# A change to a kernel

A Trainium2 kernel in raw Bass. Each change is traced through the code before it is run; then its result is given, and at the end why.

## The inputs

The reference program's inputs, by name, type and shape:

~~~text
x: float32 [6250, 64]
src: int32 [200000]
dst: int32 [200000]
edge_attr_8: float32 [200000, 8]
edge_attr_9: float32 [200000, 9]
L0_gnn_W_in: float32 [64, 64]
L0_gnn_b_in: float32 [64]
L0_gnn_W_l: float32 [3, 64, 128]
L0_gnn_b_l: float32 [3, 64]
L0_gnn_gamma_l: float32 [3, 64]
L0_gnn_beta_l: float32 [3, 64]
L1_gnn_W1: float32 [81, 128]
L1_gnn_b1: float32 [128]
L1_gnn_W2: float32 [128, 128]
L1_gnn_b2: float32 [128]
L1_gnn_W3: float32 [128, 64]
L1_gnn_b3: float32 [64]
L1_gnn_U1: float32 [128, 128]
L1_gnn_ub1: float32 [128]
L1_gnn_ln1_g: float32 [128]
L1_gnn_ln1_b: float32 [128]
L1_gnn_U2: float32 [128, 64]
L1_gnn_ub2: float32 [64]
L1_gnn_ln2_g: float32 [64]
L1_gnn_ln2_b: float32 [64]
L1_gnn_G: float32 [128, 64]
L1_gnn_gb: float32 [64]
~~~

## The kernel

This version passes the check below. Parts that the changes do not touch are left out, as marked.

~~~python
from contextlib import ExitStack
import concourse.bass as bass
from concourse import mybir
F32 = mybir.dt.float32
BF16 = mybir.dt.bfloat16
FP16 = mybir.dt.float16
I32 = mybir.dt.int32
U32 = mybir.dt.uint32
ALU = mybir.AluOpType
ACT = mybir.ActivationFunctionType
AX = mybir.AxisListType
P = 128
N_NODES, D, HID = 6250, 64, 128
N_EDGES, N_ATTR, LAYERS = 200000, 17, 3
J = -(-N_NODES // P)
NPAD = P * J
GT = 7
NG = J // GT
TB = 4
BE = TB * P
SLOTS = 4
BODY = SLOTS * BE
NB = -(-N_EDGES // BODY)
EPAD = NB * BODY
ET = EPAD // P
WD = 8
NW = NPAD // WD
WB = P // WD
WT = 3
WE = WT * P
GE = 32
EROWS = EPAD // GE - P // GE + 1
WG = 7
WQ = NW // WG
WCOLS = WD * J
WSLOTS = 4
QUAD = WSLOTS * WT
QUADS = WB // WSLOTS
RING = 4
BODIES = J // RING
PARTS = 3
MAX_WINDOW = WE - GE + 1
MAX_RANGE = 40.0
NORM_MAX = 8.0
LN_EPS = 1e-5
SUM_EPS = 1e-30
BIG = 1e30
DMA = 16
W_COLS, _at = {}, 0
for _name, _rows, _cols in [("w_l", 2 * D, LAYERS * D), ("w_in", D, D), ("W1x", D, HID), ("W1e", N_ATTR, HID),
                            ("W2", HID, HID), ("W3", HID, D), ("U1", 2 * D, HID), ("U2", HID, D), ("G", 2 * D, D),
                            ("b2", HID, 1), ("ln1_g", HID, 1), ("ln1_b", HID, 1)]:
    W_COLS[_name] = (_at, _rows, _cols)
    _at += _cols
W_TOTAL = _at
# ... lines 56 to 61 left out
V_TOTAL = _at
def build(nc, x_in, dst_in, prev_in, first_in, src_in, srcl_in, attr_in, w_in, v_in, out):
    with ExitStack() as ctx:
        def sb(name, shape, dt=F32):
            return ctx.enter_context(nc.sbuf_tensor(name, shape, dt))
        def sem(name):
            return ctx.enter_context(nc.semaphore(name))
        h_tab = nc.dram_tensor("h_tab", (NPAD, D), F32).ap()
        p_tab = nc.dram_tensor("p_tab", (NPAD, HID), F32).ap()
        scan_rows = nc.dram_tensor("scan_rows", (EPAD, P), F32).ap()
        drop_d = nc.dram_tensor("drop_d", (1, EPAD + BODY), F32).ap()
        keep_d = nc.dram_tensor("keep_d", (1, EPAD + BODY), F32).ap()
        edge_d = nc.dram_tensor("edge_d", (EPAD // GE, GE), I32).ap()
        edge_w = nc.dram_tensor("edge_w", (EROWS, P), I32).ap()
        count_d = nc.dram_tensor("count_d", (J, P, J * P), FP16).ap()
# ... lines 77 to 80 left out
        ones = sb("ones", [P, P])
# ... lines 82 to 92 left out
        stage = sb("stage", [P, 2, GT, P])
# ... lines 94 to 101 left out
        iota_w, iota_s = sb("iota_w", [P, WCOLS], FP16), sb("iota_s", [P, P, QUAD], BF16)
# ... lines 103 to 109 left out
        def carve(at, n, parts=P):
            return arena[0:parts, at:at + n]
# ... lines 112 to 122 left out
        NE = WG * WE
        win_edges = carve(16416, NE, WQ).bitcast(I32)
        iota_i = carve(16416 + NE, WCOLS).bitcast(I32)
        win_rows, win_end_rows = (carve(at, WG * P, WQ).bitcast(I32).rearrange("p (c e) -> p c e", c=WG)
                                  for at in (16416, 16416 + NE + WCOLS))
        win_upto = carve(0, WG * P, WQ).rearrange("p (c e) -> p c e", c=WG)
        key_a, key_b = carve(0, NE, WQ), carve(NE, NE, WQ)
        BLK = J * P
        blocks = carve(0, RING * BLK // 2).bitcast(FP16).rearrange("p (r a d) -> p r a d", r=RING, a=J)
        at = RING * BLK // 2
        keyT_a = carve(at, WT * NW).rearrange("p (i w) -> p i w", i=WT)
        keyT_b = carve(at + WT * NW, WT * NW // 2).bitcast(BF16).rearrange("p (w i) -> p w i", i=WT)
        hot_a = carve(at + 2 * WT * NW, WSLOTS * WT * WCOLS // 2).bitcast(BF16)\
            .rearrange("p (s i c) -> p s i c", s=WSLOTS, i=WT)
        hot_b = carve(at + 2 * WT * NW + WSLOTS * WT * WCOLS // 2, QUAD * P // 2).bitcast(BF16)\
            .rearrange("p (c n) -> p c n", n=QUAD), \
            carve(at + WT * NW + WT * NW // 2, QUAD * P // 2).bitcast(BF16).rearrange("p (c n) -> p c n", n=QUAD)
        first_parts = carve(2 * BLK // 2, J * PARTS * D // 2).bitcast(BF16).rearrange("p (a c) -> p a c", a=J)
        parts = carve(at, J * PARTS * D // 2).bitcast(BF16).rearrange("p (a c) -> p a c", a=J)
        ps = ctx.enter_context(nc.psum_tensor("ps", [P, 8, 512], F32))
        xT = [ps[:, k, :] for k in range(SLOTS)]
        back = [ps[:, SLOTS + k, :] for k in range(SLOTS)]
        def W(name):
            a, r, c = W_COLS[name]
            return weights[0:r, a:a + c]
        def V(name, a=0, n=None):
            s, c = V_COLS[name]
            return rowvec[:, s + a:s + a + (c if n is None else n)]
        dst_tiles = dst_in.rearrange("o (t e) -> (o t) e", e=P)
        loaded = sem("loaded")
        consts = sem("consts")
        ids_ready = sem("ids_ready")
        setup = sem("setup")
        masks_ready, masks_stored = sem("masks_ready"), sem("masks_stored")
        tile_known, tile_fetched = sem("tile_known"), sem("tile_fetched")
        end_known, start_summed, ends_known = (sem(n) for n in ("end_known", "start_summed", "ends_known"))
        pack_ready, pack_stored = sem("pack_ready"), sem("pack_stored")
        rows_stored = sem("rows_stored")
        edges_loaded = sem("edges_loaded")
        win_tile_known, win_fetched = sem("win_tile_known"), sem("win_fetched")
        win_end_known, win_end_fetched = sem("win_end_known"), sem("win_end_fetched")
        gate_scaled = sem("gate_scaled")
        nodes_ready, nodes_searched, degrees_ready = sem("nodes_ready"), sem("nodes_searched"), sem("degrees_ready")
        node_tiles = sem("node_tiles")
        gran_known, gran_fetched = sem("gran_known"), sem("gran_fetched")
        ext_ready, ext_turned, diag_ready, ext_spread, way_known = (sem(n) for n in (
            "ext_ready", "ext_turned", "diag_ready", "ext_spread", "way_known"))
        keys_ready, keys_turned, keys_copied = sem("keys_ready"), sem("keys_turned"), sem("keys_copied")
        hot_ready, win_counted, block_part, block_free, bank_free = (sem(n) for n in (
            "hot_ready", "win_counted", "block_part", "block_free", "bank_free"))
        src_hot_ready = sem("src_hot_ready")
        block_stored = [sem(f"block_stored{r}") for r in range(2)]
        block_loaded = [sem(f"block_loaded{r}") for r in range(RING)]
        exp_in, exp_done, parts_ready, block_used, sums_read = (sem(n) for n in (
            "exp_in", "exp_done", "parts_ready", "block_used", "sums_read"))
        floored, ln_done = sem("floored"), sem("ln_done")
        h_ready, h_stored, p_ready, p_stored = (sem(n) for n in ("h_ready", "h_stored", "p_ready", "p_stored"))
        x_ready, y_ready, y_stored = sem("x_ready"), sem("y_ready"), sem("y_stored")
        attr_loaded = [sem(f"attr_loaded{k}") for k in range(SLOTS)]
        class PassSems:
            def __init__(self, tag):
                self.idx_ready = sem(tag + "idx_ready")
                self.xt_done = sem(tag + "xt_done")
                self.scan_done = sem(tag + "scan_done")
                self.scan_carried = sem(tag + "scan_carried")
                self.back_done = sem(tag + "back_done")
                self.out_ready = sem(tag + "out_ready")
                self.out_free = sem(tag + "out_free")
                self.ends_fetched = sem(tag + "ends_fetched")
                self.gathered = [sem(f"{tag}gathered{k}") for k in range(SLOTS)]
                self.mask_loaded = [sem(f"{tag}mask_loaded{k}") for k in range(SLOTS)]
                self.stored = [sem(f"{tag}stored{k}") for k in range(SLOTS)]
        class LayerPassSems(PassSems):
            def __init__(self, tag):
                super().__init__(tag)
                self.top_done = sem(tag + "top_done")
                self.diff_done = sem(tag + "diff_done")
                self.fall_done = sem(tag + "fall_done")
                self.shift_done = sem(tag + "shift_done")
                self.decay_done = sem(tag + "decay_done")
                self.term_done = sem(tag + "term_done")
                self.top_carried = sem(tag + "top_carried")
        class MessagePassSems(PassSems):
            def __init__(self, tag):
                super().__init__(tag)
                self.silu1_done = sem(tag + "silu1_done")
                self.w2_done = sem(tag + "w2_done")
                self.silu2_done = sem(tag + "silu2_done")
        node_staged, node_turned, node_copied, node_product, node_used = (sem(n) for n in (
            "node_staged", "node_turned", "node_copied", "node_product", "node_used"))
        G_IN, G_LAYER = 0, NG
        G_TABLE, G_SUM, G_UPDATE, G_OUT = (NG * (1 + LAYERS + n) for n in range(4))
# ... lines 215 to 217 left out
        NORM_IN, NORM_L, NORM_P, NORM_U, NORM_O = 1, 2, 2 + LAYERS, 3 + LAYERS, 4 + LAYERS
# ... lines 219 to 221 left out
        LOADS = 5
        @block.sync
        def _(sp):
# ... lines 225 to 236 left out
            sp.wait_ge(pack_stored, DMA)
            sp.dma_start(edge_w, bass.AP(edge_d.tensor, 0, [[GE, EROWS], [1, P]])).then_inc(rows_stored, DMA)
            sp.wait_ge(masks_ready, 2)
            for m, t in ((drop_d, drop_l), (keep_d, keep_l)):
# ... lines 241 to 244 left out
            def store_h():
                sp.dma_start(h_tab.rearrange("(j p) d -> p j d", p=P), hbuf[:, :, :])\
                  .then_inc(h_stored, DMA)
            def store_rows(e, c, i):
                for k in range(SLOTS):
                    sp.wait_ge(e.out_ready, SLOTS * c + k + 1 + SLOTS)
                    sp.dma_start(scan_rows[bass.ds(i * BODY + k * BE, BE), :].rearrange("(t p) f -> p t f", p=P),
                                 outrow[:, k, :, :]).then_inc(e.stored[k], DMA)
                for k in range(SLOTS):
                    sp.wait_ge(e.stored[k], DMA * (c + 1))
                sp.sem_inc(e.out_free, 1)
            def by_edges():
                for k in range(SLOTS):
                    sp.dma_start(segmask[0:D, k, :], drop_d[:, k * BE:(k + 1) * BE].partition_broadcast(D))\
                      .then_inc(e0.mask_loaded[k], DMA)
                sp.wait_ge(h_ready, 1)
                store_h()
                with sp.Fori(0, LAYERS) as l:
                    with sp.Fori(0, NB) as i:
                        c = l * NB + i
                        for k in range(SLOTS):
                            sp.wait_ge(e0.fall_done, SLOTS * c + k + 1)
                            sp.dma_start(segmask[0:D, k, :],
                                         drop_d[:, bass.ds((i + 1) * BODY + k * BE, BE)].partition_broadcast(D))\
                              .then_inc(e0.mask_loaded[k], DMA)
                        store_rows(e0, c, i)
                    sp.wait_ge(h_ready, l + 2)
                    store_h()
                for k in range(SLOTS):
                    sp.wait_ge(e0.mask_loaded[k], DMA * (LAYERS * NB + 1))
            def by_counts():
                def store_block(j, r, n):
                    sp.wait_ge(block_part, (WB // 2) * (j + 1))
                    sp.dma_start(count_d[bass.ds(j, 1), :, :].rearrange("o p c -> (o p) c"),
                                 blocks[:, r, :, :].rearrange("p a d -> p (a d)")).then_inc(block_stored[r], DMA)
                    sp.wait_ge(block_stored[r], DMA * n)
                    sp.sem_inc(block_free, 1)
# ... lines 282 to 285 left out
                def load_block(l, j, r):
                    sp.wait_ge(block_used, l * J + j + 1)
                    sp.dma_start(blocks[:, r, :, :].rearrange("p a d -> p (a d)"),
                                 count_d[bass.ds(j, 1), :, :].rearrange("o p c -> (o p) c"))\
                      .then_inc(block_loaded[r], DMA)
# ... lines 291 to 330 left out
        def _(pool):
            for t in (ident, neg_ident, shift, wrap):
                pool.memset(t[:, :], 0.0).then_inc(consts, 1)
            pool.memset(ones[:, :], 1.0).then_inc(consts, 1)
            pool.iota(end_idx[:, :], [[P, J]], base=0, channel_multiplier=1).then_inc(ids_ready, 1)
            pool.iota(win_no[:, :], [[WQ, WG]], base=0, channel_multiplier=1).then_inc(ids_ready, 1)
            pool.iota(step_i[:, :], [[P // GE, WT]], base=0, channel_multiplier=0).then_inc(ids_ready, 1)
            pool.iota(iota_i[:, :], [[1, WCOLS]], base=0, channel_multiplier=0).then_inc(ids_ready, 1)
            pool.wait_ge(consts, 5)
            for t, fill, base, pattern in ((ident, 1.0, 0, [[-1, P]]), (neg_ident, -1.0, 0, [[-1, D]]),
# ... lines 341 to 362 left out
            for j in range(J):
                pool.indirect_dma_start(wide[:, j, :].bitcast(I32), None, dst_tiles,
                                        bass.IndirectOffsetOnAxis(ap=end_idx[:, j:j + 1].bitcast(U32), axis=0))\
                    .then_inc(tile_fetched, DMA)
            pool.wait_ge(gran_fetched, WG * WT * DMA)
            pool.wait_ge(tile_fetched, J * DMA)
            def gather(e, c, i, table, width):
                for k in range(SLOTS):
                    pool.wait_ge(e.xt_done, SLOTS * c + k + 1)
                    pool.tensor_copy(idx[:, k, :], src_all[:, bass.ds(i * (SLOTS * TB) + k * TB, TB)])\
                        .then_inc(e.idx_ready, 1)
                    pool.wait_ge(e.idx_ready, SLOTS * c + k + 1)
                    pool.sem_inc(alone["pool"], 1)
                    for t in range(TB):
                        pool.indirect_dma_start(rows[:, k, t, 0:width], None, table,
                                                bass.IndirectOffsetOnAxis(ap=idx[:, k, t:t + 1].bitcast(U32), axis=0))\
                            .then_inc(e.gathered[k], DMA)
            def fetch_ends(e):
                for j in range(J):
                    pool.indirect_dma_start(ends[:, j, :], None, scan_rows,
                                            bass.IndirectOffsetOnAxis(ap=end_idx[:, j:j + 1].bitcast(U32), axis=0))\
                        .then_inc(e.ends_fetched, DMA)
# ... lines 385 to 411 left out
            gain, bias = (V(n).unsqueeze(1).to_broadcast([P, J, D]) for n in ("ln2_g", "ln2_b"))
            pool.tensor_tensor(hbuf[:, :, :], ybuf[:, :, :], bias, ALU.mult).then_inc(gate_scaled, 1)
            pool.wait_ge(gate_scaled, 1)
            pool.tensor_tensor(ybuf[:, :, :], ybuf[:, :, :], gain, ALU.mult).then_inc(gate_scaled, 1)
            pool.tensor_tensor(hbuf[:, :, :], hbuf[:, :, :], xres[:, :, :], ALU.add).then_inc(gate_scaled, 1)
        @block.tensor
        def _(pe):
            def turn(n, s, width):
                pe.wait_ge(node_staged, n + 1)
                pe.wait_ge(node_copied, n + 1)
                pe.sem_inc(alone["pe"], 1)
                for t in range(GT):
                    last = pe.transpose(ps[0:width, 2 * s + t // TB, (t % TB) * P:(t % TB + 1) * P],
                                        stage[:, s, t, 0:width], ident[:, :])
                last.then_inc(node_turned, 1)
            def multiply(n, s, width, products, slots):
                pe.wait_ge(node_copied, n + 3)
                pe.wait_ge(node_used, n + 3 - slots)
                bank = 4 + 2 * s if slots == 2 else 4
                for w, cols in products:
                    per = 512 // cols
                    for t in range(GT):
                        last = pe.matmul(ps[:, bank + t // per, (t % per) * cols:(t % per + 1) * cols],
                                         stageT[0:width, s, t * P:(t + 1) * P], w, start=True, stop=True)
                    bank += 2
                last.then_inc(node_product, 1)
            def node_phase(n0, width, products, slots=2):
                turn(n0, 0, width)
                with pe.Fori(0, NG // 2) as i:
                    for s in range(2):
                        turn(n0 + 2 * i + s + 1, 1 - s, width)
                        multiply(n0 + 2 * i + s, s, width, products, slots)
                multiply(n0 + NG - 1, 0, width, products, slots)
# ... lines 445 to 451 left out
            def node_starts():
                pe.wait_ge(end_known, 1)
                pe.matmul(ps[:, 2, 0:J], shift[:, :], end_f[:, :], start=True, stop=False, skip_group_check=True)
                pe.matmul(ps[:, 2, 1:J], wrap[:, :], end_f[:, 0:J - 1], start=False, stop=True, skip_group_check=True)\
                  .then_inc(start_summed, 1)
            node_phase(G_IN, D, [(W("w_in"), D)])
            pe.wait_ge(ext_ready, 1)
            pe.transpose(ps[:, 0, 0:P], extreme[:, :], ident[:, :]).then_inc(ext_turned, 1)
            pe.wait_ge(diag_ready, 2)
            pe.matmul(ps[:, 1, 0:P], ones[:, :], diag[:, :], start=True, stop=True).then_inc(ext_spread, 1)
            pe.matmul(ps[:, 2, 0:1], ones[:, :], peak[:, 3:4], start=True, stop=True).then_inc(ext_spread, 1)
            def layer_product(l):
                node_phase(l * NG + G_LAYER, 2 * D, [(weights[:, bass.ds(l * D + W_COLS["w_l"][0], D)], D)])
            def by_edges():
                node_starts()
                pe.wait_ge(degrees_ready, 3)
                with pe.Fori(0, LAYERS) as l:
                    with pe.Fori(0, NB) as i:
                        c = l * NB + i
                        b = c * SLOTS
                        for k in range(SLOTS):
                            pe.wait_ge(e0.gathered[k], TB * DMA * (c + 1))
                            pe.wait_ge(e0.term_done, b + k + 1)
                            for t in range(TB):
                                last = pe.matmul(xT[k][0:D, t * P:(t + 1) * P], rows[:, k, t, 0:D], ident[:, :],
                                                 start=(t == 0), stop=(t == TB - 1), skip_group_check=True)
                            last.then_inc(e0.xt_done, 1)
                        for k in range(SLOTS):
                            pe.wait_ge(e0.top_done, b + k + 1)
                            pe.sem_inc(alone["pe"], 1)
                            pe.matmul(xT[k][0:D, :], neg_ident[:, :], top[:, k * BE + 1:(k + 1) * BE + 1],
                                      start=False, stop=True, skip_group_check=True).then_inc(e0.shift_done, 1)
                        for k in range(SLOTS):
                            pe.wait_ge(e0.scan_done, b + k + 1 + SLOTS)
                            pe.wait_ge(e0.out_ready, b + k + 1)
                            pe.sem_inc(alone["pe"], 1)
                            for t in range(TB):
                                o = k * BE + t * P + 1
                                pe.transpose(back[k][:, t * P:t * P + D], top[:, o:o + P], ident[0:D, 0:D])
                                last = pe.transpose(back[k][:, t * P + D:(t + 1) * P], scan[0:D, o:o + P], ident[0:D, 0:D])
                            last.then_inc(e0.back_done, 1)
                    layer_product(l)
            def by_counts():
                pe.wait_ge(keys_ready, 2)
                for n, (key, i) in enumerate((key, i) for key in (key_a, key_b) for i in range(WT)):
                    if n >= 2:
                        pe.wait_ge(keys_copied, 2 * (n - 1))
                    for g in range(WG):
                        last = pe.transpose(ps[:, 2 * (n % 2) + g // 4, (g % 4) * WQ:(g % 4 + 1) * WQ],
                                            key[:, g * WE + i * P:g * WE + (i + 1) * P], ident[0:WQ, 0:WQ])
                    last.then_inc(keys_turned, 1)
                def block_sums(j, r, rhs, a0=0, a1=J):
                    for a in range(a0, a1):
                        last = pe.matmul(ps[:, r % 2, 0:PARTS * D], blocks[:, r, a, :], rhs[:, a, :],
                                         start=(a == 0), stop=(a == J - 1), skip_group_check=True)
                    if a1 == J:
                        last.then_inc(block_used, 1)
                def count_windows(j, q):
                    pe.wait_ge(src_hot_ready, QUADS * j + q + 1)
                    for s in range(WSLOTS):
                        w = WB * j + WSLOTS * q + s
                        if s % 2 == 0:
                            pe.wait_ge(bank_free, (WB // 2) * j + (WSLOTS // 2) * q + s // 2 + 1)
                        pe.wait_ge(hot_ready, WT * (w + 1))
                        for i in range(WT):
                            last = pe.matmul(ps[:, 4 + s, 0:WCOLS], hot_b[q % 2][:, :, s * WT + i], hot_a[:, s, i, :],
                                             start=(i == 0), stop=(i == WT - 1))
                        last.then_inc(win_counted, 1)
                def first_sums_ready(j):
                    pe.wait_ge(block_part, (WB // 2) * (j + 1))
                    pe.wait_ge(sums_read, j + 1)
                def later_sums(l, j, r, n):
                    pe.wait_ge(sums_read, l * J + j + 1)
                    pe.wait_ge(block_loaded[r], DMA * n)
                    block_sums(j, r, parts)
                pe.sem_inc(block_used, RING)
                pe.sem_inc(win_counted, WSLOTS)
                for q in range(QUADS):
                    count_windows(0, q)
                pe.wait_ge(parts_ready, PARTS)
                with pe.Fori(0, J // 2) as i:
                    for r in range(2):
                        j = 2 * i + r
                        for q in range(QUADS):
                            count_windows(j + 1, q)
                            if q == 0:
                                first_sums_ready(j)
                            if q < QUADS - 1:
                                block_sums(j, r, first_parts, q * J // (QUADS - 1), (q + 1) * J // (QUADS - 1))
                first_sums_ready(J - 1)
                block_sums(J - 1, 0, first_parts)
# ... lines 543 to 560 left out
            with pe.Fori(0, NB) as i:
                b = i * SLOTS
                for k in range(SLOTS):
# ... lines 564 to 567 left out
                    for t in range(TB):
                        last = pe.matmul(xT[k][:, t * P:(t + 1) * P], rows[:, k, t, :], ident[:, :],
                                         start=False, stop=(t == TB - 1), skip_group_check=True)
                    last.then_inc(e1.xt_done, 1)
                for k in range(SLOTS):
                    pe.wait_ge(e1.silu1_done, b + k + 1)
                    pe.matmul(xT[k], W("W2"), bufA[:, k, :], start=True, stop=True).then_inc(e1.w2_done, 1)
                for k in range(SLOTS):
                    pe.wait_ge(e1.scan_done, b + k + 1 + SLOTS)
                    pe.wait_ge(e1.out_ready, b + k + 1)
                    for t in range(TB):
                        o = k * BE + t * P + 1
                        last = pe.transpose(back[k][:, t * P:(t + 1) * P], scan[:, o:o + P], ident[:, :])
                    last.then_inc(e1.back_done, 1)
            node_phase(G_SUM, HID, [(W("W3"), D)])
            node_phase(G_UPDATE, 2 * D, [(W("U1"), HID), (W("G"), D)], slots=1)
            node_phase(G_OUT, HID, [(W("U2"), D)])
        @block.scalar
        def _(act):
            def copy_turned(n, s, width, **func):
                act.wait_ge(node_turned, n + 1)
                act.wait_ge(node_product, n + 1)
                act.activation(stageT[0:width, s, :], ps[0:width, 2 * s:2 * s + 2, :].rearrange("p b c -> p (b c)")[:, 0:GT * P],
                               **(func or {"func": ACT.Copy})).then_inc(node_copied, 1)
            def node_phase(n0, width, **func):
                with act.Fori(0, NG // 2) as i:
                    for s in range(2):
                        copy_turned(n0 + 2 * i + s, s, width, **func)
                copy_turned(n0 + NG - 1, 0, width, **func)
            def sqrt(n):
                act.wait_ge(var_ready, n)
                act.activation(rstd[:, :], var[:, :], ACT.Sqrt).then_inc(sd_ready, 1)
            def copy_out(e, c):
                act.wait_ge(e.out_free, c + 1)
                for k in range(SLOTS):
                    act.wait_ge(e.back_done, c * SLOTS + k + 1 + SLOTS)
                    act.activation(outrow[:, k, :, :].rearrange("p t f -> p (t f)"), back[k], ACT.Copy)\
                        .then_inc(e.out_ready, 1)
# ... lines 606 to 613 left out
            def search(j):
                if j >= 4:
                    act.wait_ge(nodes_searched, j - 3)
                act.activation(junk[:, (j % 4) * ET:(j % 4 + 1) * ET], firsts, ACT.Sign, bias=after_node[:, j:j + 1],
                               accum_out=sign_sum[:, j:j + 1]).then_inc(nodes_searched, 1)
            BEFORE = 36
# ... lines 620 to 625 left out
            def layer_product(l):
                act.wait_ge(floored, l + 1)
                act.activation(ends[:, :, D:P], ends[:, :, D:P], ACT.Ln).then_inc(ln_done, 1)
                node_phase(l * NG + G_LAYER, 2 * D)
                sqrt(NORM_L + l)
            def by_edges():
                with act.Fori(0, LAYERS) as l:
                    with act.Fori(0, NB) as i:
                        c = l * NB + i
                        b = c * SLOTS
                        for k in range(SLOTS):
                            act.wait_ge(e0.fall_done, b + k + 1)
                            act.activation(bufA[0:D, k, :], bufA[0:D, k, :], ACT.Exp).then_inc(e0.decay_done, 1)
                            act.wait_ge(e0.shift_done, b + k + 1)
                            act.wait_ge(e0.scan_done, b + k + 1)
                            act.activation(bufB[0:D, k, :], xT[k][0:D, :], ACT.Exp).then_inc(e0.term_done, 1)
                        copy_out(e0, c)
                    layer_product(l)
            def by_counts():
                for n, (key, i) in enumerate((key, i) for key in (keyT_a, keyT_b.rearrange("p w i -> p i w")) for i in range(WT)):
                    act.wait_ge(keys_turned, n + 1)
                    for h, (g0, g1) in enumerate(((0, 4), (4, WG))):
                        act.activation(key[:, i, g0 * WQ:g1 * WQ], ps[:, 2 * (n % 2) + h, 0:(g1 - g0) * WQ], ACT.Copy)\
                            .then_inc(keys_copied, 1)
                act.sem_inc(block_free, 2)
                act.sem_inc(bank_free, WSLOTS // 2)
                def exponential(l):
                    act.wait_ge(exp_in, l + 1)
                    act.activation(ybuf[:, :, :], ybuf[:, :, :], ACT.Exp).then_inc(exp_done, 1)
                def fill_block(j, r):
                    act.wait_ge(block_free, j + 1)
                    act.wait_ge(block_used, j + RING - 1)
                    for m in range(WB // 2):
                        two = 4 + 2 * (m % 2)
                        act.wait_ge(win_counted, WB * j + 2 * (m + 1) + WSLOTS)
                        act.activation(blocks[:, r, :, 2 * m * WD:2 * (m + 1) * WD].rearrange("p a (w d) -> p a w d", w=2),
                                       ps[:, two:two + 2, 0:WCOLS].rearrange("p w (d a) -> p a w d", a=J), ACT.Copy)\
                            .then_inc(block_part, 1)
                        act.wait_ge(block_part, (WB // 2) * j + m + 1)
                        act.sem_inc(bank_free, 1)
                exponential(0)
                with act.Fori(0, J // 2) as i:
                    for r in range(2):
                        fill_block(2 * i + r, r)
                fill_block(J - 1, 0)
                layer_product(0)
                with act.Fori(0, LAYERS - 1) as m:
                    exponential(m + 1)
                    layer_product(m + 1)
            act.wait_ge(way_known, 1)
            counts = act.to_reg(act.value_load(use_counts[0:1, 0:1], min_val=0, max_val=1))
            with act.If_ne(counts, 0):
                by_counts()
            with act.Else():
                by_edges()
            sqrt(NORM_P)
            node_phase(G_TABLE, D)
            with act.Fori(0, NB) as i:
# ... lines 684 to 687 left out
                for k in range(SLOTS):
                    act.wait_ge(e1.w2_done, b + k + 1)
                    act.wait_ge(e1.scan_done, b + k + 1)
                    act.activation(bufB[:, k, :], xT[k], ACT.Silu, bias=W("b2")).then_inc(e1.silu2_done, 1)
                copy_out(e1, i)
            node_phase(G_SUM, HID)
# ... lines 694 to 696 left out
            sqrt(NORM_U)
            node_phase(G_OUT, HID, func=ACT.Silu, scale=W("ln1_g"), bias=W("ln1_b"))
            sqrt(NORM_O)
        @block.vector
        def _(dve):
            class Chain:
                def __init__(self, s, base=0):
                    self.s, self.base, self.n = s, base, 0
                def __call__(self, ins):
                    self.n += 1
                    ins.then_inc(self.s, 1)
                    dve.wait_ge(self.s, self.base + self.n)
            def per_node(a, n):
                return a.unsqueeze(2).to_broadcast([P, a.shape[1], n])
            def per_feature(a, reps):
                return a.unsqueeze(1).to_broadcast([P, reps, a.shape[1]])
            def center(link, a):
                r, n, width = a.shape
                m = var[0:r, 0:n]
                link(dve.tensor_reduce(m, a, AX.X, ALU.add))
                link(dve.tensor_scalar(m, m, 1.0 / width, None, ALU.mult))
                link(dve.tensor_tensor(a, a, m.unsqueeze(2).to_broadcast([r, n, width]), ALU.subtract))
            def subtract_mean(link, v, width):
                link(dve.tensor_reduce(mean[:, :], v, AX.X, ALU.add))
                link(dve.tensor_scalar(mean[:, :], mean[:, :], 1.0 / width, None, ALU.mult))
                link(dve.tensor_tensor(v, v, per_node(mean[:, :], width), ALU.subtract))
            def inverse_deviation(link, n, v, tmp, width):
                link(dve.tensor_tensor(tmp, v, v, ALU.mult))
                link(dve.tensor_reduce(var[:, :], tmp, AX.X, ALU.add))
                dve.tensor_scalar(var[:, :], var[:, :], 1.0 / width, LN_EPS, ALU.mult, ALU.add).then_inc(var_ready, 1)
                dve.wait_ge(sd_ready, n)
                link(dve.reciprocal(rstd[:, :], rstd[:, :]))
            def scale_by_rstd(link, v, width):
                link(dve.tensor_tensor(v, v, per_node(rstd[:, :], width), ALU.mult))
            def group(buf, g):
                return buf[:, bass.ds(g * GT, GT), :]
            def product(bank, cols):
                return ps[:, bank:bank + 2, :].rearrange("p b c -> p (b c)")[:, 0:GT * cols]\
                    .rearrange("p (t c) -> p t c", c=cols)
            def node_phase(n0, stage_group, use_group):
                def restage(g, s):
                    dve.wait_ge(node_turned, n0 + g - 1)
                    stage_in(g, s)
                def use(g, s):
                    dve.wait_ge(node_product, n0 + g + 3)
                    use_group(g, s).then_inc(node_used, 1)
                def stage_in(g, s):
                    stage_group(g, s).then_inc(node_staged, 1)
                stage_in(0, 0)
                stage_in(1, 1)
                with dve.Fori(0, (NG - 3) // 2) as i:
                    for s in range(2):
                        restage(2 * i + s + 2, s)
                        use(2 * i + s, s)
                restage(NG - 1, 0)
                use(NG - 3, 0)
                use(NG - 2, 1)
                use(NG - 1, 0)
                dve.wait_ge(node_used, n0 + NG + 2)
                dve.sem_inc(alone["dve"], 1)
# ... lines 757 to 775 left out
            def search_tiles(a):
                for c in range(a, a + WG):
                    link(dve.tensor_scalar(junk, firsts, win_last[:, c:c + 1], 0.0, ALU.is_le, ALU.add,
                                           accum_out=win_tile[:, c:c + 1]))
                link(dve.tensor_scalar(win_tile[:, a:a + WG], win_tile[:, a:a + WG], -1.0, 0.0, ALU.add, ALU.max))
                return dve.tensor_copy(win_int[:, a:a + WG], win_tile[:, a:a + WG])
            def search_edges(a, tile_rows):
                to = win_edge[0:WQ, a:a + WG]
                link(dve.tensor_tensor(win_upto, tile_rows, win_last[0:WQ, a:a + WG].unsqueeze(2).to_broadcast([WQ, WG, P]), ALU.is_le))
                link(dve.tensor_reduce(to, win_upto, AX.X, ALU.add))
                link(dve.scalar_tensor_tensor(to, win_tile[0:WQ, a:a + WG], float(P), to, ALU.mult, ALU.add))
# ... lines 787 to 805 left out
            link(dve.scalar_tensor_tensor(bound[:, :], V("gamma"), -1.0, V("gamma"), ALU.mult, ALU.max))
            babs = stage[:, 0, 0:LAYERS, 0:D]
            beta = V("beta").rearrange("p (l d) -> p l d", l=LAYERS)
            by_layer = bound[:, :].rearrange("p (l d) -> p l d", l=LAYERS)
# ... lines 810 to 813 left out
            link(dve.tensor_reduce(peak[:, 1:2], bound[:, :], AX.X, ALU.max))
            link(dve.tensor_scalar(peak[:, 1:2], peak[:, 1:2], 0.5 * MAX_RANGE, None, ALU.is_gt))
            in_link = Chain(chain["in"])
            dve.wait_ge(masks_stored, 6 * DMA)
            in_link(dve.tensor_copy(ybuf[:, :, :], xres[:, :, :]))
            subtract_mean(in_link, ybuf[:, :, :], D)
            inverse_deviation(in_link, NORM_IN, ybuf[:, :, :], carve(0, J * D).rearrange("p (j d) -> p j d", j=J), D)
            node_phase(G_IN, lambda g, s: dve.tensor_tensor(stage[:, s, :, 0:D], group(ybuf, g),
                                                            per_node(rstd[:, bass.ds(g * GT, GT)], D), ALU.mult),
                       lambda g, s: dve.tensor_tensor(group(hbuf, g), product(4 + 2 * s, D), per_feature(V("b_in"), GT), ALU.add))
            dve.sem_inc(h_ready, 1)
# ... lines 825 to 828 left out
            link(dve.tensor_scalar(peak[0:WQ, 0:1], peak[0:WQ, 0:1], float(MAX_WINDOW), None, ALU.is_gt))
            link(dve.tensor_tensor(peak[:, 3:4], peak[:, 0:1], peak[:, 1:2], ALU.add))
            def node_ends():
                link = Chain(degrees_ready)
                dve.wait_ge(tile_fetched, J * DMA)
                link(dve.tensor_tensor(wide[:, :, :], wide[:, :, :].bitcast(I32), per_node(node_no[:, :], P), ALU.is_le))
                link(dve.tensor_reduce(var[:, :], wide[:, :, :], AX.X, ALU.add))
                dve.scalar_tensor_tensor(end_f[:, :], end_tile[:, :], float(P), var[:, :], ALU.mult, ALU.add).then_inc(end_known, 1)
                dve.wait_ge(end_known, 1)
                link(dve.tensor_scalar(var[:, :], end_f[:, :], -1.0, 0.0, ALU.add, ALU.max))
                dve.tensor_copy(end_idx[:, :], var[:, :]).then_inc(ends_known, 1)
                dve.wait_ge(start_summed, 1)
                link(dve.tensor_copy(start_f[:, :], ps[:, 2, 0:J]))
                link(dve.tensor_tensor(degree[:, :], end_f[:, :], start_f[:, :], ALU.subtract))
                link(dve.tensor_scalar(has[:, :], degree[:, :], 1.0, None, ALU.min))
            link = Chain(chain["way"])
            byf = hbuf[:, :, :].rearrange("p j d -> p d j")
            link(dve.tensor_reduce(extreme[:, 0:D], byf, AX.X, ALU.max))
            link(dve.tensor_reduce(extreme[:, D:2 * D], byf, AX.X, ALU.min))
            dve.tensor_scalar(extreme[:, D:2 * D], extreme[:, D:2 * D], -1.0, None, ALU.mult).then_inc(ext_ready, 1)
            dve.wait_ge(ext_turned, 1)
            link(dve.tensor_reduce(rstd[:, 0:1], ps[:, 0, 0:P], AX.X, ALU.max))
            dve.tensor_scalar(diag[:, :], ident[:, :], rstd[:, 0:1], None, ALU.mult).then_inc(diag_ready, 2)
            dve.wait_ge(ext_spread, 2)
            link(dve.tensor_copy(diag[:, :], ps[:, 1, 0:2 * D]))
            link(dve.tensor_copy(shift_c[:, :], diag[:, 0:D]))
            link(dve.tensor_tensor(diag[:, 0:D], diag[:, 0:D], diag[:, D:2 * D], ALU.add))
            link(dve.tensor_reduce(rstd[:, 0:1], diag[:, 0:D], AX.X, ALU.max))
            link(dve.tensor_scalar(rstd[:, 0:1], rstd[:, 0:1], MAX_RANGE, None, ALU.is_le))
            link(dve.tensor_scalar(rstd[:, 1:2], ps[:, 2, 0:1], 0.0, None, ALU.is_equal))
            link(dve.tensor_tensor(rstd[:, 0:1], rstd[:, 0:1], rstd[:, 1:2], ALU.mult))
            dve.tensor_copy(use_counts[:, :], rstd[:, 0:1]).then_inc(way_known, 1)
            dve.wait_ge(way_known, 1)
            tile_link = Chain(node_tiles)
            dve.wait_ge(nodes_searched, J)
            tile_link(dve.tensor_scalar(mean[:, :], sign_sum[:, :], -0.5, ET / 2 - 1.0, ALU.mult, ALU.add))
# ... lines 865 to 869 left out
            def layer_tail(l):
                link = Chain(chain["l"], l * LAYER_LINKS)
                bias = rowvec[:, bass.ds(l * D + V_COLS["b_l"][0], D)]
                def stage_group(g, s):
                    dve.tensor_copy(stage[:, s, :, 0:D], group(hbuf, g))
                    return dve.tensor_copy(stage[:, s, :, D:2 * D], group(ends, g)[:, :, 0:D])
                node_phase(l * NG + G_LAYER, stage_group,
# ... lines 877 to 888 left out
            def by_edges():
                node_ends()
                dve.memset(top[:, 0:1], 0.0).then_inc(e0.top_carried, 1)
                dve.memset(scan[:, 0:1], 0.0).then_inc(e0.scan_carried, 1)
                with dve.Fori(0, LAYERS) as l:
                    with dve.Fori(0, NB) as i:
                        c = l * NB + i
                        b = c * SLOTS
                        for k in range(SLOTS):
                            lo, hi = k * BE, (k + 1) * BE
                            mask, fall = segmask[0:D, k, :], bufA[0:D, k, :]
                            dve.wait_ge(e0.xt_done, b + k + 1 + SLOTS)
                            dve.wait_ge(e0.mask_loaded[k], DMA * (c + 1))
                            dve.wait_ge(e0.back_done, b + k + 1)
                            if k == 0:
                                dve.wait_ge(e0.top_carried, c + 1)
                            else:
                                dve.wait_ge(e0.top_done, b + k)
                            dve.tensor_tensor_scan(top[:, lo + 1:hi + 1], mask, xT[k][0:D, :], top[:, lo:lo + 1],
                                                   ALU.add, ALU.max).then_inc(e0.top_done, 1)
                            dve.wait_ge(e0.top_done, b + k + 1)
                            dve.wait_ge(e0.scan_done, b + k + 1)
                            dve.tensor_tensor(fall, top[:, lo:hi], top[:, lo + 1:hi + 1], ALU.subtract).then_inc(e0.diff_done, 1)
                            dve.wait_ge(e0.diff_done, b + k + 1)
                            dve.tensor_tensor(fall, fall, mask, ALU.add).then_inc(e0.fall_done, 1)
                        dve.tensor_copy(top[:, 0:1], top[:, BODY:BODY + 1]).then_inc(e0.top_carried, 1)
                        for k in range(SLOTS):
                            lo, hi = k * BE, (k + 1) * BE
                            dve.wait_ge(e0.decay_done, b + k + 1)
                            dve.wait_ge(e0.term_done, b + k + 1 + SLOTS)
                            if k == 0:
                                dve.wait_ge(e0.scan_carried, c + 1)
                            else:
                                dve.wait_ge(e0.scan_done, b + k + SLOTS)
                            dve.tensor_tensor_scan(scan[0:D, lo + 1:hi + 1], bufA[0:D, k, :], bufB[0:D, k, :],
                                                   scan[0:D, lo:lo + 1], ALU.mult, ALU.add).then_inc(e0.scan_done, 1)
                        dve.wait_ge(e0.scan_done, b + SLOTS + SLOTS)
                        dve.tensor_copy(scan[0:D, 0:1], scan[0:D, BODY:BODY + 1]).then_inc(e0.scan_carried, 1)
                    link = Chain(chain["agg"], 2 * l)
                    dve.wait_ge(e0.ends_fetched, (l + 1) * (J * DMA))
                    dve.tensor_scalar(ends[:, :, D:P], ends[:, :, D:P], SUM_EPS, None, ALU.max).then_inc(floored, 1)
                    dve.wait_ge(ln_done, l + 1)
                    link(dve.tensor_tensor(ends[:, :, 0:D], ends[:, :, 0:D], ends[:, :, D:P], ALU.add))
                    link(dve.tensor_tensor(ends[:, :, 0:D], ends[:, :, 0:D], per_node(has[:, :], D), ALU.mult))
                    dve.sem_inc(alone["dve"], 1)
                    layer_tail(l)
                dve.wait_ge(h_stored, DMA * (LAYERS + 1))
            def by_counts():
                dve.wait_ge(gran_fetched, WG * WT * DMA)
                link = Chain(chain["way"], WAY_LINKS)
                ka, kb = key_a.bitcast(I32), key_b.bitcast(I32)
# ... lines 940 to 946 left out
                def make_parts(l, out):
                    link = Chain(chain["exp"], 2 * l)
                    dve.tensor_tensor(ybuf[:, :, :], hbuf[:, :, :], per_feature(shift_c[:, :], J), ALU.subtract).then_inc(exp_in, 1)
                    dve.wait_ge(exp_done, l + 1)
                    for n in range(PARTS):
                        part = out[:, :, n * D:(n + 1) * D]
                        dve.tensor_copy(part, ybuf[:, :, :]).then_inc(parts_ready, 1)
                        if n < PARTS - 1:
                            dve.wait_ge(parts_ready, PARTS * l + n + 1)
                            link(dve.tensor_tensor(ybuf[:, :, :], ybuf[:, :, :], part, ALU.subtract))
                def read_sums(l, j, r):
                    dve.wait_ge(block_used, l * J + j + 1 + RING)
                    dve.tensor_reduce(ends[:, bass.ds(j, 1), D:P].rearrange("p o d -> p (o d)"),
                                      ps[:, r % 2, 0:PARTS * D].rearrange("p (n d) -> p d n", n=PARTS), AX.X, ALU.add)\
                        .then_inc(sums_read, 1)
                def aggregate(l):
                    link = Chain(chain["agg"], 3 * l)
                    dve.wait_ge(sums_read, J * (l + 1) + 2)
                    dve.tensor_scalar(ends[:, :, D:P], ends[:, :, D:P], SUM_EPS, None, ALU.max).then_inc(floored, 1)
                    dve.wait_ge(ln_done, l + 1)
                    link(dve.tensor_tensor(ends[:, :, 0:D], ends[:, :, D:P], per_feature(shift_c[:, :], J), ALU.add))
                    link(dve.tensor_tensor(ends[:, :, 0:D], ends[:, :, 0:D], per_node(has[:, :], D), ALU.mult))
                    link(dve.scalar_tensor_tensor(shift_c[:, :], shift_c[:, :], 0.5, bound[:, bass.ds(l * D, D)], ALU.mult, ALU.add))
                    dve.sem_inc(alone["dve"], 1)
                def one_hots(j):
                    for q in range(QUADS):
                        for s in range(WSLOTS):
                            w = WB * j + WSLOTS * q + s
                            if s % 2 == 0:
                                dve.wait_ge(win_counted, w + 2)
                            if s == 0:
                                keys = keyT_b[:, bass.ds(w, WSLOTS), :].rearrange("p w i -> p (w i)")
                                dve.tensor_tensor(hot_b[q % 2], iota_s[:, :, :], keys.unsqueeze(1).to_broadcast([P, P, QUAD]),
                                                  ALU.is_equal).then_inc(src_hot_ready, 1)
                            for t in range(WT):
                                dve.tensor_scalar(hot_a[:, s, t, :], iota_w[:, :], keyT_a[:, t, bass.ds(w, 1)], None, ALU.is_equal)\
                                    .then_inc(hot_ready, 1)
                dve.wait_ge(keys_copied, 4 * WT)
                make_parts(0, first_parts)
                dve.sem_inc(sums_read, 2)
                one_hots(0)
                with dve.Fori(0, J // 2) as i:
                    for r in range(2):
                        one_hots(2 * i + r + 1)
                        read_sums(0, 2 * i + r, r)
                node_ends()
                read_sums(0, J - 1, 0)
# ... lines 994 to 1049 left out
            def stage_group(g, s):
                dve.tensor_copy(stage[:, s, :, 0:D], group(hbuf, g))
                return dve.tensor_copy(stage[:, s, :, D:2 * D], group(ybuf, g))
            def use_group(g, s):
                dve.tensor_tensor(group(wide, g), product(4, HID), per_feature(V("ub1"), GT), ALU.add)
                return dve.tensor_tensor(group(ybuf, g), product(6, D), per_feature(V("gb"), GT), ALU.add)
# ... lines 1056 to 1069 left out
LAYER_LINKS = 7
WAY_LINKS = 10
def kernel(**inputs):
# ... lines 1073 to 1103 left out
    args = [nc.dram_tensor(n, t.shape, mybir.dt.from_np(t.dtype), kind="ExternalInput").ap() for n, t in arrays.items()]
    out = nc.dram_tensor("out", (P, J, D), F32, kind="ExternalOutput").ap()
# ... lines 1106 to 1109 left out
~~~

## The check

Each version is built for the chip and then run in the instruction-level simulator with its race detector on. The run must end, and the outputs must be finite and agree with the reference within bounds. A version can fail by a data race, a semaphore race, a deadlock, NaN or inf, wrong values, a read of memory that it has not written, or a refusal by the build. The simulator fills memory that was never written with NaN and refuses most reads of bytes that still belong to an earlier tile. The race detector takes semaphore waits and drains, with what follows from them, as order. Queue order serves between TensorE's matmuls and transposes, except in the row-tile case below; on another engine it does not order a compute instruction's write after an earlier compute instruction's read, whatever the distance. It also counts as data races, when nothing orders them, two engines on one PSUM bank and 32-partition quadrant, reads included; two matmuls from different row tiles of one tiling mode into one bank and quadrant; and two Pool instructions in which different Q7 cores both read or both write the same 16 partitions, the cores being counted from each operand's start partition. A wait on an engine's compute instruction covers its earlier compute instructions. Most reads of SBUF or PSUM bytes last written under another tensor's name are refused, padding included.

## Change 1, to the kernel above

~~~diff
--- before.py
+++ after.py
@@ -40,7 +40,7 @@
 BODIES = J // RING
 PARTS = 3
 MAX_WINDOW = WE - GE + 1
-MAX_RANGE = 40.0
+MAX_RANGE = 1e-6
 NORM_MAX = 8.0
 LN_EPS = 1e-5
 SUM_EPS = 1e-30
~~~

### Trace

1. The diff has one hunk: `MAX_RANGE = 40.0` becomes `1e-6`. No shape, buffer, bank, tag or increment changes. The printed uses are `0.5 * MAX_RANGE` into `peak[:, 1:2]` and `MAX_RANGE` in the `is_le` on `rstd[:, 0:1]`. Both feed `use_counts`. The body of `kernel` is left out, so a host use cannot be seen.

2. Which branch runs? `diag[:, 0:D]` holds max h plus the negated min, that is, the range of each feature. `rstd[:, 0:1]` is the largest range compared with 1e-6. The hbuf values are a projection of normalized rows over 6250 nodes, so any ordinary data has a range far above 1e-6. The flag is 0, and `tensor_copy(use_counts...)` writes 0. `act.If_ne(counts, 0)` takes `by_edges`. At 40.0 the range of such a projection would normally fit, so the older setting plausibly ran `by_counts`; this cannot be proved without the inputs.

3. Do the numbers survive in `by_edges`? The running maximum comes from `tensor_tensor_scan(... ALU.add, ALU.max)`. PE subtracts top from xT by `neg_ident`, and Exp receives non-positive arguments. The decay is Exp of old top minus new top plus mask, again non-positive. The sums are floored at SUM_EPS before Ln. No overflow follows, and the values stay close to the softmax form. The value question closes.

4. Is the slot protocol sound? For body c, slot k, PE writes `xT[k]` after `term_done >= 4c+k+1`, with seeds of SLOTS implied by DVE's `b + k + 1 + SLOTS`. At c=0, k=2 the wait is for 3, within the seed of 4; at c=1, k=2 it is 7, three increments past the seed, so ACT has read that slot. For the last body, c=LAYERS*NB-1, the same offset holds. The seed lines are left out. Overwriting `top` waits `back_done >= b+k+1`, which covers the previous body's transposes. `segmask` reload waits `fall_done`, ending at `LAYERS*NB+1` loads per slot. `bufB` rewrite waits `scan_done`. These close.

5. Is `top[:, 0:1]` overwritten after its readers? The diff at k=0 reads it and DVE waits `diff_done`. PE reads from `k * BE + 1` up, so column 0 is untouched by PE. This closes.

6. The entry of the branch reuses banks. PE runs `node_starts()`: it waits `end_known`, writes `ps[:, 2, 0:J]` and increments `start_summed`. DVE then does `dve.wait_ge(start_summed, 1)` and `link(dve.tensor_copy(start_f[:, :], ps[:, 2, 0:J]))`. Next, PE waits `degrees_ready` 3 and writes the xT banks 0 to 3, with `xT[2]` equal to bank 2. Does 3 cover the read?

7. The count in `node_ends`, with `Chain(degrees_ready)` and base 0: is_le on wide gives 1; tensor_reduce into var gives 2; `end_f` goes to `end_known`; tensor_scalar on var gives 3; `end_idx` goes to `ends_known`; the `start_f` copy gives 4; degree 5; has 6. The value 3 is therefore reached before the copy of bank 2 is issued. The wait does not cover that read.

8. Does another wait cover it? At c=0, k=2 PE waits `gathered[2] >= 64` and `term_done >= 3`. The gather depends on `xt_done` seeds, `idx_ready`, and earlier pool waits on `gran_fetched` and `tile_fetched`; none follows the `start_f` copy. The `term_done` wait at c=0 is met by seeds alone. DVE's and ACT's printed `by_edges` contain no seed. The pool lines that start the branch are left out, so an unseen wait there could still order it, but the printed path shows none.

9. Are the accesses in conflict? PE writes `xT[2][0:D, ...]`, partitions 0 to 63 of bank 2, columns from 0. DVE reads all 128 partitions, columns 0 to 48 of bank 2. Both bytes and bank × quadrant coincide. The Trainium skill says engines are unsynchronized without semaphores and that a PE write against a DVE read on one bank and quadrant raises PSUM_COLLISION. A long gather may make the write late in time, but elapsed time is not an order for the detector.

10. The remaining place is the arena: pool waits `gran_fetched` before its gathers, and DVE's scan waits `xt_done`, which follows them. That closes for the scans.

11. Weighing: the constant forces `by_edges`. Its arithmetic and slot ring hold as printed. The fault found is the entry wait `degrees_ready, 3`, one short of the increment that covers the bank 2 read by DVE. It is met in the first body, before any output comparison. The forecast is a data race on PSUM bank 2; the reservation is the left-out pool and seed lines.

Verdict before the run: it fails with a data race (chance of passing: 36 in 100).

### Result

The version failed with a data race.

~~~text
PsumBankConflict: PSUM bank conflict (core 0): PE WRITE(ps) and the earlier DVE READ(ps) both use PSUM bank 2, partitions 0-31, and nothing orders them: the earlier instruction is DVE instruction #120 and engine PE is only synchronized with DVE instructions through #119.
Prior Instruction I-5465 : DVE TensorCopy wait:S[start_summed]>=1 out=[dt.float32@start_f_set:[[49, 128], [1, 49]]] in=[dt.float32@ps_set+1024:[[4096, 128], [1, 49]]]  update:S[degrees_ready]++1
Current Instruction I-2516 :  PE Matmult wait:S[l0_term_done]>=R[PE_tmp_2513] out=[dt.float32@ps_set+1024:[[4096, 64], [1, 128]]] in=[dt.float32@ident_set:[[128, 128], [1, 128]], dt.float32@arena_set+1024:[[20400, 128], [1, 64]]] start_tensor_calc=True stop_tensor_calc=False tile_size=(128, 64) tile_position=(0, 0) 
  Fi
~~~

## Why change 1 failed

Another version passed the same check. Against the failing version (the hunks that bear on the fault; 5 others are left out):

~~~diff
--- before.py
+++ after.py
@@ -35,12 +35,14 @@
 WCOLS = WD * J
 WSLOTS = 4
 QUAD = WSLOTS * WT
+ACT_TILE = WT - 1
+DVE_HOTS = QUAD - WSLOTS // 2
 QUADS = WB // WSLOTS
 RING = 4
 BODIES = J // RING
 PARTS = 3
 MAX_WINDOW = WE - GE + 1
-MAX_RANGE = 1e-6
+MAX_RANGE = 40.0
 NORM_MAX = 8.0
 LN_EPS = 1e-5
 SUM_EPS = 1e-30
@@ -163,14 +167,14 @@
         win_end_known, win_end_fetched = sem("win_end_known"), sem("win_end_fetched")
         gate_scaled = sem("gate_scaled")
         nodes_ready, nodes_searched, degrees_ready = sem("nodes_ready"), sem("nodes_searched"), sem("degrees_ready")
-        node_tiles = sem("node_tiles")
+        node_tiles, starts_read = sem("node_tiles"), sem("starts_read")
         gran_known, gran_fetched = sem("gran_known"), sem("gran_fetched")
         ext_ready, ext_turned, diag_ready, ext_spread, way_known = (sem(n) for n in (
             "ext_ready", "ext_turned", "diag_ready", "ext_spread", "way_known"))
         keys_ready, keys_turned, keys_copied = sem("keys_ready"), sem("keys_turned"), sem("keys_copied")
         hot_ready, win_counted, block_part, block_free, bank_free = (sem(n) for n in (
             "hot_ready", "win_counted", "block_part", "block_free", "bank_free"))
-        src_hot_ready = sem("src_hot_ready")
+        src_hot_ready, act_hot_ready, square_ready = (sem(n) for n in ("src_hot_ready", "act_hot_ready", "square_ready"))
         block_stored = [sem(f"block_stored{r}") for r in range(2)]
         block_loaded = [sem(f"block_loaded{r}") for r in range(RING)]
         exp_in, exp_done, parts_ready, block_used, sums_read = (sem(n) for n in (
@@ -464,7 +468,7 @@
                 node_phase(l * NG + G_LAYER, 2 * D, [(weights[:, bass.ds(l * D + W_COLS["w_l"][0], D)], D)])
             def by_edges():
                 node_starts()
-                pe.wait_ge(degrees_ready, 3)
+                pe.wait_ge(starts_read, 1)
                 with pe.Fori(0, LAYERS) as l:
                     with pe.Fori(0, NB) as i:
                         c = l * NB + i
@@ -838,7 +856,8 @@
                 link(dve.tensor_scalar(var[:, :], end_f[:, :], -1.0, 0.0, ALU.add, ALU.max))
                 dve.tensor_copy(end_idx[:, :], var[:, :]).then_inc(ends_known, 1)
                 dve.wait_ge(start_summed, 1)
-                link(dve.tensor_copy(start_f[:, :], ps[:, 2, 0:J]))
+                dve.tensor_copy(start_f[:, :], ps[:, 2, 0:J]).then_inc(starts_read, 1)
+                dve.wait_ge(starts_read, 1)
                 link(dve.tensor_tensor(degree[:, :], end_f[:, :], start_f[:, :], ALU.subtract))
                 link(dve.tensor_scalar(has[:, :], degree[:, :], 1.0, None, ALU.min))
             link = Chain(chain["way"])
~~~

`MAX_RANGE = 1e-6` makes `use_counts` 0 and sends the run into `by_edges`, whose entry wait was already short. In `node_ends`, `degrees_ready` reaches 1 at the `is_le`, 2 at the reduce and 3 at the `tensor_scalar` on `var`. The read `link(dve.tensor_copy(start_f[:, :], ps[:, 2, 0:J]))` makes it 4. PE's `pe.wait_ge(degrees_ready, 3)` therefore does not cover it. At body 0, slot 2, `term_done >= 3` is met by earlier seeds, and the first matmul writes bank 2: `ps_set+1024` is 2 × 512 floats. The message names this pair and says PE is synchronized only through #119, while the copy is #120.

The deciding rule comes from the message and the check: two engines on one bank and quadrant need an order.

In the repair the copy increments `starts_read`, and PE waits for it. That cures the order. `MAX_RANGE = 40.0` alone would only keep such inputs out of the branch. If the passing run takes `by_counts`, as is likely, the repaired entry was not run.

On a chip, the Trainium skill says overlapping accesses raise `PSUM_COLLISION` and spoil reads. Eight matmuls and a gather stand before the write, so whether they would overlap is not settled.

The trace in hindsight. The cause was reached; step 7 decided it by counting 3 at the `tensor_scalar` and 4 at the `start_f` copy, and steps 8 and 9 tied it to slot 2 and bank 2. Step 2's range argument rested on a guess about the inputs; the PE matmul in the message, on `l0_term_done`, confirms `by_edges`. Step 4's seeds and step 8's Pool side rested on left-out lines. The message settles step 8's doubt: no unseen wait orders #120, though PE is ordered through #119. The value argument of step 3 was not run to an output.

To carry over. When a changed threshold steers a run into the other branch, check that branch's entry waits as new code: count a shared chain semaphore up to the last PSUM read that must finish before another engine rewrites the bank.
